# A change to a kernel

A Trainium2 kernel in raw Bass. Each change is traced through the code before it is run; then its result is given, and at the end why.

## The inputs

The reference program's inputs, by name, type and shape:

~~~text
L0_attn_x: float32 [8, 256, 256]
L0_attn_Wq: float32 [256, 256]
L0_attn_bq: float32 [256]
L0_attn_Wk: float32 [64, 256]
L0_attn_bk: float32 [64]
L0_attn_Wv: float32 [64, 256]
L0_attn_bv: float32 [64]
L0_attn_Wo: float32 [256, 256]
L0_attn_bo: float32 [256]
L0_attn_q_gain: float32 [16]
L0_ffn_router_w: float32 [8, 256]
L0_ffn_gate_w: float32 [8, 512, 256]
L0_ffn_up_w: float32 [8, 512, 256]
L0_ffn_down_w: float32 [8, 256, 512]
~~~

## The kernel

This version passes the check below. Parts that the changes do not touch are left out, as marked.

~~~python
from contextlib import ExitStack
import concourse.bass as bass
from concourse import mybir
F32, F16, BF16 = mybir.dt.float32, mybir.dt.float16, mybir.dt.bfloat16
I32 = mybir.dt.int32
ALU, ACT, AX = mybir.AluOpType, mybir.ActivationFunctionType, mybir.AxisListType
P = 128
B, S, D = 8, 256, 256
H, KVH = 16, 4
HD = D // H
E, I = 8, 512
TOP_P = 0.9
LN_EPS = 1e-5
RMS_EPS = 1.1920929e-07
NT = B * S // P
BT = 4
BLK = BT * P
KD = D // P
KI = I // P
QKVW = D + 2 * KVH * HD
QK = H + KVH
G = H // KVH
W3 = KD * I
VW = 3 * HD + 1
XS = 1024.0
WTOP = 14
TANH_C = 0.5 * 2.0 ** -WTOP / XS
H_C = 2.0 ** (-3 - 1 - 2 * WTOP - 20)
CF_C = 0.5 * 2.0 ** (3 - WTOP)
MASKED = -64.0
RANGES = {"fp": (0, 31), "wp": (3, 7), "ff": (4, 35), "ap": (8, 23), "qk": (9, 24), "a3": (10, 25), "hd": (12, 27),
          "pw": (13, 28), "os": (14, 29), "op": (15, 30), "st": (24, 35)}
CUTS = sorted({n for a, b in RANGES.values() for n in (a, b + 1) if n >= 4} | {5, 7})
RUNS = list(zip(CUTS, CUTS[1:]))
def active(n):
    return {f for f, (a, b) in RANGES.items() if a <= n <= b}
class Lane:
    def __init__(self, sem, stage, labels, extra=0):
        self.sem, self.labels = sem, labels
        self.first = RANGES[stage][0]
        self.per = len(labels)
        self.credit = self.per + extra
    def inc(self, instr, label):
        assert label in self.labels
        instr.then_inc(self.sem, 1)
    def value(self, n, label):
        return self.per * (n - self.first + 1) + self.labels.index(label) + 1
    def wait(self, eng, n, label):
        eng.wait_ge(self.sem, self.value(n, label))
BANK_USES = [
# ... lines 51 to 64 left out
USE = {"qk": 0, "op.tp": 1, "pw": 2, "sc0": 3, "fp.tp": 4, "pt0": 6, "a3": 7, "op.mm": 8, "pv0": 9, "sc1": 10,
       "fp.lg": 11, "pt1": 12}
def build(nc, d):
    with ExitStack() as ctx:
        def sb(name, shape, dt):
            return ctx.enter_context(nc.sbuf_tensor(name, shape, dt))
        def sem(name):
            return ctx.enter_context(nc.semaphore(name))
        X = sb("X", [P, NT, D], F32)
        W = sb("W", [P, E, 2, 3, W3], F16)
        room = sb("room", [P, 3 * W3], F32)
        stage = room[:, :].rearrange("p (j w) -> p j w", j=3)
        NP3 = 3 * G * P
        P32 = room[:, 0:NP3].rearrange("p (b g k) -> p b g k", b=3, g=G)
        PH, PL = (room[:, NP3 + j * NP3 // 2:NP3 + (j + 1) * NP3 // 2].bitcast(F16).rearrange(
            "p (b g k) -> p b g k", b=3, g=G) for j in range(2))
        XS16 = sb("XS16", [P, 2, 2, KD, BT, P], F16)
        HS = sb("HS", [P, 2, 2, KI, BLK], F16)
        TS = sb("TS", [P, 2, BLK], F32)
        H32 = sb("H32", [P, 2, BLK], F32)
        WT = sb("WT", [P, NT // BT, BT, E], F32)
        WTC = sb("WTC", [P, 2, BT], F32)
        MXW = sb("MXW", [P, 3], F32)
        MAW = sb("MAW", [P, 3], F32)
        PEW = sb("PEW", [P, 3], F32)
        SCW = sb("SCW", [P, 3], F32)
        GUD = sb("GUD", [P, 1], F32)
        TSC = sb("TSC", [P, E, 1], F32)
        CF = sb("CF", [P, E, 1], F32)
        RW = sb("RW", [P, KD, E], F32)
        WQKV = sb("WQKV", [P, KD, QKVW], F32)
        WO = sb("WO", [P, KD, D], F32)
        BQKV = sb("BQKV", [P, QKVW], F32)
        BO = sb("BO", [P, D], F32)
        GN = sb("GN", [P, H], F32)
        AG = sb("AG", [P, KVH, G], F32)
        SGN = sb("SGN", [P, H], F32)
        COS = sb("COS", [P, 2, HD // 2], F32)
        SIN = sb("SIN", [P, 2, HD // 2], F32)
        NSIN = sb("NSIN", [P, 2, HD // 2], F32)
        ident = sb("ident", [P, P], F32)
        ident16 = sb("ident16", [P, P], F16)
        MB = sb("MB", [P, G, P], F16)
        LOW = sb("LOW", [P, E, E], F32)
        MH = sb("MH", [P, QK], F32)
        LN = {k: (sb(f"ST{k}", [P, 6], F32), sb(f"MV{k}", [P, 2], F32), sb(f"VE{k}", [P, 1], F32),
                  sb(f"RS{k}", [P, 1], F32), sb(f"XN{k}", [P, D], F32), sb(f"XT{k}", [P, KD, P], F32))
              for k in ("f", "a")}
        NM = sb("NM", [P, 1], F32)
        EX = sb("EX", [P, E], F32)
        ES = sb("ES", [P, 1], F32)
        EC = sb("EC", [P, 1], F32)
        PR = sb("PR", [P, E], F32)
        EQ = sb("EQ", [P, E, E], F32)
        GT = sb("GT", [P, E, E], F32)
        CUM = sb("CUM", [P, E], F32)
        QKV = sb("QKV", [P, QKVW], F32)
        SQ = sb("SQ", [P, QK * HD], F32)
        SS = sb("SS", [P, QK], F32)
        MS = sb("MS", [P, QK], F32)
        RR = sb("RR", [P, QK], F32)
        QN = sb("QN", [P, QK * HD], F32)
        RA = sb("RA", [P, QK * HD], F32)
        RB = sb("RB", [P, QK, 2, HD // 2], F32)
        QS = sb("QS", [P, H, 4, HD], F16)
        KS = sb("KS", [P, KVH, 2, 4, HD], F16)
        VR = sb("VR", [P, 2, KVH, HD], F32)
        VS = sb("VS", [P, 3, 2, KVH, VW], BF16)
        QT = sb("QT", [P, 2, 2, H // 2, P], F16)
        KT = sb("KT", [P, 2, KVH, 2, 2, P], F16)
        MX = sb("MX", [P, 2, G], F32)
        NB = sb("NB", [P, 2, G], F32)
        RC = sb("RC", [P, 2 * G], F32)
        RD = sb("RD", [P, 2 * G, HD], F32)
        OB = sb("OB", [P, 2, 2, KVH, G * HD], F32)
        OS = sb("OS", [P, D], F32)
        OT = sb("OT", [P, KD, P], F32)
        GB = [ctx.enter_context(nc.psum_tensor(f"G{i}", [P, BLK], F32)) for i in range(2)]
        UB = [ctx.enter_context(nc.psum_tensor(f"U{i}", [P, BLK], F32)) for i in range(2)]
        YB = ctx.enter_context(nc.psum_tensor("YB", [P, BLK], F32))
        BA, BB, BC = (ctx.enter_context(nc.psum_tensor(f"B{c}", [P, BLK], F32)) for c in "ABC")
# ... lines 146 to 152 left out
        items = range(2)
        L = {}
        for name, stage_, labels in [
# ... lines 156 to 158 left out
            ("p_ap", "ap", ["tp"]), ("p_qk", "qk", ["qkv"]), ("p_a3", "a3", ["qt", "kt"]),
            ("p_hd", "hd", ["sa0", "sb0", "pt0.0", "pt0.1", "pt0.2", "pv0", "sa1", "sb1", "pt1.0", "pt1.1", "pt1.2"]),
            ("p_pw", "pw", ["pv"]), ("p_op", "op", ["tp", "mm"]),
            ("a_ff", "ff", [f"{s}{i}" for i in range(8) for s in ("tanh", "hi")]),
            ("a_xt", "fp", ["xt"]), ("a_rt", "fp", ["ex"]),
            ("a_wp", "wp", [f"hi{x}.{j}" for x in items for j in range(3)]),
            ("a_ap", "ap", ["xt"]), ("a_a3", "a3", ["qhi", "khi0", "khi1", "qe"]),
            ("a_hd", "hd", [f"{s}{x}.{i}" for x in items for s, c in (("e", 8), ("h", 3)) for i in range(c)]),
            ("a_op", "op", ["ot"]),
            ("v_ff", "ff", [f"{s}{i}" for i in range(8) for s in ("t", "h")]),
            ("v_y", "ff", [f"y{i}" for i in range(8)]), ("v_wc", "ff", ["wc0", "wc1"]),
            ("v_ln", "fp", ["stats", "aggr", "eps", "xn"]), ("v_sp", "fp", ["xh", "xl"]),
            ("v_rt", "fp", ["mx", "rc", "p", "eq", "gt", "cum", "wt"]),
            ("v_wp", "wp", [f"{s}{x}" for x in items for s in ("mx.0.", "mx.1.", "mx.2.", "cl", "pe", "rc", "sc", "tsc", "gu", "cf", "lo.0.", "lo.1.", "lo.2.")]),
            ("v_al", "ap", ["stats", "aggr", "eps", "xn"]),
            ("v_qk", "qk", ["qb", "ss", "ms"]),
            ("v_a3", "a3", ["qn", "rb0", "rb1", "r", "qlo", "klo0", "klo1", "ke0", "ke1"]),
            ("v_hd", "hd", ["mx0.0", "mx0.1", "nb0.0", "mx0.2", "nb0.1", "l0.0", "l0.1", "l0.2", "rc0", "rd0", "ob0",
                            "mx1.0", "mx1.1", "nb1.0", "mx1.2", "nb1.1", "l1.0", "l1.1", "l1.2"]),
            ("v_pw", "pw", ["rc", "rd", "ob"]), ("v_op", "op", ["ad"]),
            ("g_ff", "ff", [f"lo{i}" for i in range(8)]),
            ("g_ln", "fp", ["rs"]), ("g_rt", "fp", ["eq", "b", "bp"]), ("g_wp", "wp", ["ar0", "ar1"]),
            ("g_al", "ap", ["rs", "bo"]), ("g_qk", "qk", ["sq", "rr", "sg", "v1", "r1", "v2", "r2", "v3"]), ("g_a3", "a3", ["ra"]),
            ("g_os", "os", ["os"]),
            ("g_hd", "hd", ["k0.0", "k0.1", "k1.0", "k1.1"]),
        ]:
            extra = {"p_y": 4, "v_y": 4, "a_wp": 3, "v_wp": 13, "g_wp": 1}.get(name, 0)
            L[name] = Lane(sem(name), stage_, labels, extra)
        def give_credit(eng, prefix):
            for name, lane in L.items():
                if name.startswith(prefix):
                    eng.sem_inc(lane.sem, lane.credit)
        def wait_apart(lane, eng, n, label):
            lane.wait(eng, n, label)
            if not isinstance(n, int):
                eng.sem_inc(s_apart, 1)
        def steps(eng, body):
            for a, b in RUNS:
                if b - a == 1:
                    body(a, active(a))
                else:
                    with eng.Fori(a, b) as n:
                        body(n, active(a))
        def blk(n):
            return ((n - 4) // BT) % (NT // BT)
        def xpar(n):
            return (n // BT + 1) % 2
        def bank_ready(eng, n, act, use, banks="ABC"):
# ... lines 207 to 226 left out
        def pe_gu(eng, n, act, i):
            h, m = divmod(i, 4)
            e = (n % 4) * 2 + h
            if i == 0:
                L["v_sp"].wait(eng, n - 1 if "fp" in act else 31, "xl")
            if i % 4 == 0 and "wp" in act:
                L["a_wp"].wait(eng, n if h else n - 1, f"hi{1 - h}.2")
                L["v_wp"].wait(eng, n if h else n - 1, f"lo.2.{1 - h}")
            if i < 2:
                L["v_ff"].wait(eng, n - 1, f"h{i + 6}")
            else:
                L["v_ff"].wait(eng, n, f"h{i - 2}")
# ... lines 239 to 247 left out
        def pe_y(eng, n, i):
# ... lines 249 to 253 left out
            elif i == 4:
                L["a_ff"].wait(eng, n, "hi3")
            L["v_y"].wait(eng, n - 1 if i == 0 else n, f"y{(i - 1) % 8}")
            if isinstance(n, int) and n == 4:
                L["a_rt"].wait(eng, 3, "ex")
# ... lines 259 to 269 left out
        def pe_tp(eng, lane, ready, n, k_, bank, c):
            L[ready].wait(eng, n, "xn")
            for k in range(KD):
                mm = eng.transpose(bank[:, c + k * P:c + (k + 1) * P], LN[k_][4][:, k * P:(k + 1) * P], ident[:, :])
            L[lane].inc(mm, "tp")
        def pe_lg(eng, n, bank):
            L["a_xt"].wait(eng, n, "xt")
            for k in range(KD):
                mm = eng.matmul(bank[:, 0:E], LN["f"][5][:, k, :], RW[:, k, :], start=(k == 0), stop=(k == KD - 1))
            L["p_lg"].inc(mm, "lg")
        def pe_qkv(eng, n, act):
            bank_ready(eng, n, act, "qk")
            L["a_ap"].wait(eng, n - 1, "xt")
            for k in range(KD):
                mm = eng.matmul(BA[:, 0:QKVW], LN["a"][5][:, k, :], WQKV[:, k, :], start=(k == 0), stop=(k == KD - 1))
            L["p_qk"].inc(mm, "qkv")
# ... lines 286 to 318 left out
        def pe_pt(eng, n, act, it):
            for b, bank in enumerate((BA, BB, BC)):
                if b == 0:
                    L["g_hd"].wait(eng, n, f"k{it}.0")
                elif b == 1:
                    L["a_hd"].wait(eng, n, f"e{it}.7")
                else:
                    L["g_hd"].wait(eng, n, f"k{it}.1")
                bank_ready(eng, n, act, f"pt{it}", "ABC"[b])
                for g in range(G):
                    mm = eng.transpose(bank[:, g * P:(g + 1) * P], P32[:, b, g, :], ident[:, :])
                L["p_hd"].inc(mm, f"pt{it}.{b}")
# ... lines 331 to 345 left out
        def pe_op_tp(eng, n, act):
            bank_ready(eng, n, act, "op.tp")
            L["g_os"].wait(eng, n - 1, "os")
            for k in range(KD):
                mm = eng.transpose(BB[:, k * P:(k + 1) * P], OS[:, k * P:(k + 1) * P], ident[:, :])
            L["p_op"].inc(mm, "tp")
        def pe_op_mm(eng, n, act):
            if "a3" not in act:
                bank_ready(eng, n, act, "op.mm")
            L["a_op"].wait(eng, n, "ot")
            for k in range(KD):
                mm = eng.matmul(BB[:, D:2 * D], OT[:, k, :], WO[:, k, :], start=(k == 0), stop=(k == KD - 1))
            L["p_op"].inc(mm, "mm")
# ... lines 359 to 393 left out
        def act_tanh(eng, n, i):
            e = (n % 4) * 2 + i // 4
            L["p_gu"].wait(eng, n, f"gu{i}")
            wait_apart(L["v_ff"], eng, n - 1 if i < 2 else n, f"h{(i - 2) % 8}")
            L["a_ff"].inc(eng.activation(TS[:, i % 2, :], GB[i % 2][:, :], ACT.Tanh, scale=TSC[:, e, :]), f"tanh{i}")
        def act_hi(eng, n, i):
            h, m = divmod(i, 4)
            L["v_ff"].wait(eng, n, f"h{i}")
            if m == 0:
                L["p_y"].wait(eng, n if h else n - 1, "y3" if h else "y7")
            L["a_ff"].inc(eng.activation(HS[:, h, 0, m, :], H32[:, i % 2, :], ACT.Copy), f"hi{i}")
        def act_xt(eng, n, bank=None, both=False):
            L["p_fp"].wait(eng, n, "tp")
            if both:
                L["p_ap"].wait(eng, n, "tp")
            L["v_sp"].wait(eng, n - 1, "xl")
            L["p_lg"].wait(eng, n - 1, "lg")
            L["a_xt"].inc(eng.activation(LN["f"][5][:, :, :].rearrange("p a b -> p (a b)"),
                                         (BA if bank is None else bank)[:, 0:D], ACT.Copy), "xt")
        def act_rt(eng, n, bank):
            L["p_lg"].wait(eng, n, "lg")
            L["v_rt"].wait(eng, n, "mx")
            L["a_rt"].inc(eng.activation(EX[:, :], bank[:, 0:E], ACT.Exp, bias=NM[:, 0:1], accum_out=ES[:, 0:1]), "ex")
        def act_wp(eng, n, x, js):
            e = 2 * (n - 4) + 1 + x
            wait_apart(L["v_wp"], eng, n, f"sc{x}")
            for j in js:
                L["a_wp"].inc(eng.activation(W[:, e, 0, j, :], stage[:, j, :], ACT.Copy, scale=SCW[:, j:j + 1]), f"hi{x}.{j}")
        def act_exps(eng, n, it, qt, heads):
            kv = 2 * (n % 2) + it
            L["v_hd"].wait(eng, n, f"nb{it}.{qt}")
            wait_apart(L["p_hd"], eng, n if it else n - 1, "pt0.2" if it else "pt1.2")
            for g in heads:
                if qt == 0:
                    s, p = BA[:, g * P:(g + 1) * P], P32[:, 0, g, :]
                else:
                    s = (BB, BC)[g // 2][:, (g % 2) * 2 * P:(g % 2 + 1) * 2 * P].rearrange("p (a b) -> p a b", a=2)
                    p = P32[:, 1:3, g, :]
                L["a_hd"].inc(eng.activation(p, s, ACT.Exp, bias=NB[:, qt, g:g + 1], scale=AG[:, kv, g:g + 1]),
                              f"e{it}.{qt * G + g}")
        def act_ph(eng, n, it):
            L["p_hd" if it else "p_pw"].wait(eng, n, "pv0" if it else "pv")
            for b, bank in enumerate((BA, BB, BC)):
                L["p_hd"].wait(eng, n, f"pt{it}.{b}")
                L["a_hd"].inc(eng.activation(PH[:, b, :, :].rearrange("p a b -> p (a b)"), bank[:, :], ACT.Copy), f"h{it}.{b}")
        def act_ap_xt(eng, n):
            L["p_ap"].wait(eng, n, "tp")
            L["p_qk"].wait(eng, n, "qkv") if not isinstance(n, int) or n > 8 else None
            L["a_ap"].inc(eng.activation(LN["a"][5][:, :, :].rearrange("p a b -> p (a b)"), BA[:, D:2 * D], ACT.Copy), "xt")
        def act_a3_hi(eng, n):
            L["v_a3"].wait(eng, n, "r")
            L["p_a3"].wait(eng, n - 1, "kt")
            q = RA[:, 0:H * HD].rearrange("p (h c) -> p h c", c=HD)
            k = RA[:, H * HD:].rearrange("p (h c) -> p h c", c=HD)
            L["a_a3"].inc(eng.activation(QS[:, :, 0:4:2, :], q.unsqueeze(2).broadcast_to([P, H, 2, HD]), ACT.Copy), "qhi")
            for s in range(2):
                L["a_a3"].inc(eng.activation(KS[:, :, :, s, :], k.unsqueeze(2).broadcast_to([P, KVH, 2, HD]), ACT.Copy), f"khi{s}")
        def act_qe(eng, n):
            wait_apart(L["p_a3"], eng, n, "qt")
            L["a_a3"].inc(eng.activation(QT[:, ((n - 10) // 2) % 2, n % 2, :, :].rearrange("p a b -> p (a b)"),
                                         BA[:, :].bitcast(F16), ACT.Copy), "qe")
        def act_ot(eng, n):
            L["p_op"].wait(eng, n, "tp")
            L["p_op"].wait(eng, n - 1, "mm")
            L["a_op"].inc(eng.activation(OT[:, :, :].rearrange("p a b -> p (a b)"), BB[:, 0:D], ACT.Copy), "ot")
        def act_body(eng, n, act):
            first = isinstance(n, int) and n == 4
            last = isinstance(n, int) and n == 7
            for p in range(16):
# ... lines 463 to 473 left out
                if p == 2 and "a3" in act:
                    act_a3_hi(eng, n)
                if p in (4, 12) and "wp" in act and not (last and p == 12):
                    act_wp(eng, n, p // 8, (0, 1))
                if p in (4, 12) and "hd" in act:
                    act_exps(eng, n, p // 8, 1, (0, 1))
                if p == 5 and "fp" in act:
                    act_xt(eng, n, both="ap" in act)
                if p == 5 and "ap" in act:
                    act_ap_xt(eng, n)
                if p in (5, 13) and "wp" in act and not (last and p == 13):
                    act_wp(eng, n, p // 8, (2,))
                if p in (7, 15) and "hd" in act:
                    act_ph(eng, n, p // 8)
                if p == 9 and "a3" in act:
# ... lines 489 to 493 left out
        def dve_t(eng, n, i):
            L["a_ff"].wait(eng, n, f"tanh{i}")
            L["v_ff"].inc(eng.scalar_tensor_tensor(TS[:, i % 2, :], TS[:, i % 2, :], 1.0, GB[i % 2][:, :],
                                                   ALU.add, ALU.mult), f"t{i}")
        def dve_h(eng, n, i):
            L["v_ff"].wait(eng, n, f"t{i}")
            m, j = (n, i - 2) if i >= 2 else (n - 1, i + 6)
            L["a_ff"].wait(eng, m, f"hi{j}")
            L["g_ff"].wait(eng, m, f"lo{j}")
            L["v_ff"].inc(eng.scalar_tensor_tensor(H32[:, i % 2, :], TS[:, i % 2, :], H_C, UB[i % 2][:, :],
                                                   ALU.mult, ALU.mult), f"h{i}")
        def dve_wc(eng, n, act, h):
            e = (n % 4) * 2 + h
            if h == 0:
                L["v_rt"].wait(eng, n - 1 if "fp" in act else 31, "wt")
            L["v_y"].wait(eng, n if h else n - 1, "y3" if h else "y7")
            L["v_wc"].inc(eng.tensor_tensor(WTC[:, h, :], WT[:, blk(n), :, e], CF[:, e, :].broadcast_to([P, BT]),
                                            ALU.mult), f"wc{h}")
        def dve_y(eng, n, i):
            h, m = divmod(i, 4)
            L["p_y"].wait(eng, n, f"y{i}")
            L["v_y"].wait(eng, n - 1 if h == 0 else n, f"y{(i + 4) % 8}")
            L["v_wc"].wait(eng, n - 1 if h == 0 else n, f"wc{1 - h}")
            b = blk(n) if h else blk(n - 1)
            x = X[:, b * BT + m, :]
            L["v_y"].inc(eng.scalar_tensor_tensor(x, YB[:, 0:D], WTC[:, 1 - h, m:m + 1], x, ALU.mult, ALU.add), f"y{i}")
        def dve_ln(eng, n, lane, k, t):
            ST, MV, VE, _, _, _ = LN[k]
            L[lane].inc(eng.bn_stats(ST[:, :], X[:, t, :]), "stats")
            wait_apart(L[lane], eng, n, "stats")
            L[lane].inc(eng.bn_aggr(MV[:, :], ST[:, :]), "aggr")
            L[lane].wait(eng, n, "aggr")
            L[lane].inc(eng.tensor_scalar(VE[:, :], MV[:, 1:2], LN_EPS, None, ALU.add), "eps")
        def dve_xn(eng, n, lane, glane, k, t, free):
            _, MV, _, RS, XN, _ = LN[k]
            L[glane].wait(eng, n, "rs")
            L[free].wait(eng, n - 1, "tp")
            L[lane].inc(eng.tensor_scalar(XN[:, :], X[:, t, :], MV[:, 0:1], RS[:, 0:1], ALU.subtract, ALU.mult), "xn")
        def dve_split(eng, n):
            XT = LN["f"][5]
            par, c = (n // BT) % 2, n % BT
            L["a_xt"].wait(eng, n, "xt")
            L["p_gu"].wait(eng, n - 1, "gu7") if not (isinstance(n, int) and n < 5) else None
            L["v_sp"].inc(eng.tensor_scalar(XS16[:, par, 0, :, c, :], XT[:, :, :], XS, None, ALU.mult), "xh")
            L["v_sp"].wait(eng, n, "xh")
            L["v_sp"].inc(eng.scalar_tensor_tensor(XS16[:, par, 1, :, c, :], XT[:, :, :], XS, XS16[:, par, 0, :, c, :],
                                                   ALU.mult, ALU.subtract), "xl")
        def dve_rt1(eng, n, bank):
            L["p_lg"].wait(eng, n, "lg")
            L["v_rt"].inc(eng.tensor_reduce(NM[:, :], bank[:, 0:E], AX.X, ALU.max, negate=True), "mx")
        def dve_rt2(eng, n):
            L["a_rt"].wait(eng, n, "ex")
            L["v_rt"].inc(eng.reciprocal(EC[:, :], ES[:, :]), "rc")
            L["v_rt"].wait(eng, n, "rc")
            L["v_rt"].inc(eng.tensor_scalar(PR[:, :], EX[:, :], EC[:, 0:1], None, ALU.mult), "p")
            L["v_rt"].wait(eng, n, "p")
            pf = PR[:, :].unsqueeze(1).broadcast_to([P, E, E])
            pe = PR[:, :].unsqueeze(2).broadcast_to([P, E, E])
            L["v_rt"].inc(eng.tensor_tensor(EQ[:, :, :], pf, pe, ALU.is_equal), "eq")
            L["v_rt"].inc(eng.tensor_tensor(GT[:, :, :], pf, pe, ALU.is_gt), "gt")
        def dve_rt3(eng, n):
            L["g_rt"].wait(eng, n, "bp")
            L["v_rt"].inc(eng.tensor_reduce(CUM[:, :], EQ[:, :, :], AX.X, ALU.add), "cum")
            L["v_rt"].wait(eng, n, "cum")
            L["v_rt"].inc(eng.scalar_tensor_tensor(WT[:, (n // BT) % (NT // BT), n % BT, :], CUM[:, :], TOP_P, PR[:, :],
                                                   ALU.is_le, ALU.mult), "wt")
        def dve_mx(eng, n, x, js):
            e = 2 * (n - 4) + 1 + x
            for j in js:
                eng.wait_ge(s_w[j], 16 * (e + 1))
                L["v_wp"].inc(eng.tensor_reduce(MXW[:, j:j + 1], stage[:, j, :], AX.X, ALU.max,
                                                apply_absolute_value=True), f"mx.{j}.{x}")
        def dve_scale(eng, n, x):
            e = 2 * (n - 4) + 1 + x
            L["g_wp"].wait(eng, n, f"ar{x}")
            L["v_wp"].inc(eng.tensor_scalar(MAW[:, :], MAW[:, :], 1e-30, None, ALU.max), f"cl{x}")
            L["v_wp"].wait(eng, n, f"cl{x}")
            L["v_wp"].inc(eng.tensor_scalar(PEW[:, :].bitcast(I32), MAW[:, :].bitcast(I32), 0x7F800000, None,
                                            ALU.bitwise_and), f"pe{x}")
            L["v_wp"].wait(eng, n, f"pe{x}")
            L["v_wp"].inc(eng.reciprocal(SCW[:, :], PEW[:, :]), f"rc{x}")
            L["v_wp"].wait(eng, n, f"rc{x}")
            L["v_wp"].inc(eng.tensor_scalar(SCW[:, :], SCW[:, :], 2.0 ** WTOP, None, ALU.mult), f"sc{x}")
            L["v_wp"].inc(eng.tensor_scalar(TSC[:, e, :], PEW[:, 0:1], TANH_C, None, ALU.mult), f"tsc{x}")
            L["v_wp"].inc(eng.tensor_tensor(GUD[:, :], PEW[:, 0:1], PEW[:, 1:2], ALU.mult), f"gu{x}")
            L["v_wp"].wait(eng, n, f"gu{x}")
            L["v_wp"].inc(eng.tensor_scalar(CF[:, e, :], GUD[:, :], PEW[:, 2:3], CF_C, ALU.mult, ALU.mult), f"cf{x}")
        def dve_wlo(eng, n, x, js):
            e = 2 * (n - 4) + 1 + x
            for j in js:
                L["a_wp"].wait(eng, n, f"hi{x}.{j}")
                L["v_wp"].inc(eng.scalar_tensor_tensor(W[:, e, 1, j, :], stage[:, j, :], SCW[:, j:j + 1], W[:, e, 0, j, :],
                                                       ALU.mult, ALU.subtract), f"lo.{j}.{x}")
        def dve_qb(eng, n):
            L["p_qk"].wait(eng, n, "qkv")
            L["g_qk"].wait(eng, n - 1, "v3")
            L["v_qk"].inc(eng.tensor_tensor(QKV[:, :], BA[:, 0:QKVW], BQKV[:, :], ALU.add), "qb")
        def dve_ss(eng, n):
            L["g_qk"].wait(eng, n, "sq")
            L["v_qk"].inc(eng.tensor_reduce(SS[:, :], SQ[:, :].rearrange("p (h c) -> p h c", c=HD), AX.X, ALU.add), "ss")
            L["v_qk"].wait(eng, n, "ss")
            L["v_qk"].inc(eng.tensor_scalar(MS[:, :], SS[:, :], 1.0 / HD, RMS_EPS, ALU.mult, ALU.add), "ms")
        def dve_qn(eng, n):
            L["g_qk"].wait(eng, n - 1, "sg")
            L["v_a3"].inc(eng.tensor_tensor(QN[:, :].rearrange("p (h c) -> p h c", c=HD),
                                            QKV[:, 0:QK * HD].rearrange("p (h c) -> p h c", c=HD),
                                            RR[:, :].unsqueeze(2).broadcast_to([P, QK, HD]), ALU.mult), "qn")
        def dve_rb(eng, n, a):
            L["v_a3"].wait(eng, n, "qn")
            q4 = QN[:, :].rearrange("p (h a c) -> p h a c", a=2, c=HD // 2)
            table = (SIN, NSIN)[a]
            L["v_a3"].inc(eng.tensor_tensor(RB[:, :, a, :], q4[:, :, 1 - a, :],
                                            table[:, n % 2, :].unsqueeze(1).broadcast_to([P, QK, HD // 2]), ALU.mult), f"rb{a}")
        def dve_r(eng, n):
            L["v_a3"].wait(eng, n, "rb1")
            L["g_a3"].wait(eng, n, "ra")
            L["v_a3"].inc(eng.tensor_tensor(RA[:, :], RA[:, :], RB[:, :, :, :].rearrange("p h a c -> p (h a c)"), ALU.add), "r")
        def dve_a3_lo(eng, n):
            q = RA[:, 0:H * HD].rearrange("p (h c) -> p h c", c=HD)
            k = RA[:, H * HD:].rearrange("p (h c) -> p h c", c=HD)
            L["a_a3"].wait(eng, n, "qhi")
            L["v_a3"].inc(eng.tensor_tensor(QS[:, :, 1:4:2, :], q.unsqueeze(2).broadcast_to([P, H, 2, HD]),
                                            QS[:, :, 0:4:2, :], ALU.subtract), "qlo")
            L["a_a3"].wait(eng, n, "khi1")
            for s in range(2):
                L["v_a3"].inc(eng.tensor_tensor(KS[:, :, :, 2 + s, :], k.unsqueeze(2).broadcast_to([P, KVH, 2, HD]),
                                                KS[:, :, :, s, :], ALU.subtract), f"klo{s}")
        def dve_ke(eng, n, act):
            L["p_a3"].wait(eng, n, "kt")
            if "op" in act:
                L["p_op"].wait(eng, n, "mm")
            b16 = BB[:, :].bitcast(F16)[:, 0:KVH * P].rearrange("p (a b) -> p a b", a=KVH)
            par, t = ((n - 10) // 2) % 2, n % 2
            for h in range(2):
                lo, hi = h * P // 2, (h + 1) * P // 2
                L["v_a3"].inc(eng.tensor_copy(KT[lo:hi, par, :, h, t, :], b16[lo:hi, :, :]), f"ke{h}")
        def dve_max(eng, n, it):
            kv = 2 * (n % 2) + it
            def top(j):
                x = (BA[:, :].rearrange("p (g k) -> p g k", g=G) if j == 0 else
                     (BB, BC)[j - 1][:, :].rearrange("p (g k) -> p g k", g=2))
                out = MX[:, 0, :] if j == 0 else MX[:, 1, 2 * j - 2:2 * j]
                L["v_hd"].inc(eng.tensor_reduce(out, x, AX.X, ALU.max), f"mx{it}.{j}")
            def bias(qt, label):
                L["v_hd"].wait(eng, n, label)
                L["a_hd"].wait(eng, n if it else n - 1, f"e{1 - it}.{7 if qt else 3}")
                L["v_hd"].inc(eng.scalar_tensor_tensor(NB[:, qt, :], MX[:, qt, :], -1.0, AG[:, kv, :], ALU.mult, ALU.mult),
                              f"nb{it}.{qt}")
            L["p_hd"].wait(eng, n, f"sa{it}")
            top(0)
            L["p_hd"].wait(eng, n, f"sb{it}")
            top(1)
            bias(0, f"mx{it}.0")
            top(2)
            bias(1, f"mx{it}.2")
        def dve_pl(eng, n, it, bs):
            for b in bs:
                L["a_hd"].wait(eng, n, f"h{it}.{b}")
                L["v_hd"].inc(eng.tensor_tensor(PL[:, b, :, :].rearrange("p a b -> p (a b)"), (BA, BB, BC)[b][:, :],
                                                PH[:, b, :, :].rearrange("p a b -> p (a b)"), ALU.subtract), f"l{it}.{b}")
        def dve_sum(eng, n, lane, sfx, plane, plabel):
            o = BC[:, 0:2 * G * VW].rearrange("p (g c) -> p g c", c=VW)
            L[plane].wait(eng, n, plabel)
            L[lane].inc(eng.reciprocal(RC[:, :], o[:, :, VW - 1]), f"rc{sfx}")
            L[lane].inc(eng.tensor_reduce(RD[:, :, :], o[:, :, 0:3 * HD].rearrange("p g (s c) -> p g c s", s=3), AX.X, ALU.add),
                        f"rd{sfx}")
        def dve_ob(eng, n, lane, sfx, m, kv):
            L[lane].wait(eng, n, f"rd{sfx}")
            L[lane].inc(eng.tensor_tensor(OB[:, ((m - 12) // 2) % 2, :, kv, :].rearrange("p t (g c) -> p t g c", c=HD),
                                          RD[:, :, :].rearrange("p (t g) c -> p t g c", t=2),
                                          RC[:, :].rearrange("p (t g) -> p t g", t=2).unsqueeze(3).broadcast_to([P, 2, G, HD]),
                                          ALU.mult), f"ob{sfx}")
        def dve_op(eng, n):
            L["p_op"].wait(eng, n, "mm")
            L["g_al"].wait(eng, n - 7, "bo")
            x = X[:, n - 15, :]
            L["v_op"].inc(eng.tensor_tensor(x, BB[:, D:2 * D], x, ALU.add), "ad")
        def dve_fp_ready(eng, n, act):
            if isinstance(n, int) and n < 5:
                eng.wait_ge(s_x0 if n < 4 else s_x1, 16 if n < 4 else 16 * (NT // BT - 1))
            if not isinstance(n, int) and "op" in act or isinstance(n, int) and n > 15:
                L["v_op"].wait(eng, n - 1, "ad")
        def dve_body(eng, n, act):
            first = isinstance(n, int) and n == 4
            last = isinstance(n, int) and n == 7
            for p in range(16):
# ... lines 680 to 692 left out
                    dve_sum(eng, n, "v_pw", "", "p_pw", "pv")
                if p == 2 and "a3" in act:
                    dve_r(eng, n)
                if p in (3, 11) and "hd" in act:
                    dve_max(eng, n, p // 8)
                if p == 3 and not first or p == 11:
                    dve_y(eng, n, i)
                if p == 3 and "ap" in act:
                    dve_xn(eng, n, "v_al", "g_al", "a", n - 8, "p_ap")
                if p == 5 and "a3" in act:
# ... lines 703 to 715 left out
                if p == 10 and "hd" in act:
                    dve_sum(eng, n, "v_hd", "0", "p_hd", "pv0")
                if p == 14 and "fp" in act:
                    dve_rt1(eng, n, BA)
                    dve_rt2(eng, n)
                if "wp" in act and not (last and p > 8):
                    if p in (1, 9):
                        dve_mx(eng, n, p // 8, (0, 1))
                    if p in (3, 11):
                        dve_mx(eng, n, p // 8, (2,))
                        dve_scale(eng, n, p // 8)
                    if p in (5, 13):
                        dve_wlo(eng, n, p // 8, (0, 1))
                    if p in (7, 15):
                        dve_wlo(eng, n, p // 8, (2,))
                if first and p < 8 and p % 2 == 0:
                    dve_rt1(eng, i, (BA, BB, BC, YB)[i])
                if first and p < 8 and p % 2 == 1:
                    dve_rt2(eng, i)
                    dve_rt3(eng, i)
                if p % 2 == 0:
                    if i > 0 and i not in (2, 6) and not (first and i < 5):
                        dve_y(eng, n, i - 1)
                    if p == 2 and "ap" in act:
                        L["v_y"].wait(eng, n, "y0")
                        dve_ln(eng, n, "v_al", "a", n - 8)
                    dve_t(eng, n, i)
# ... lines 743 to 754 left out
        def pool_lo(eng, n, i):
            h, m = divmod(i, 4)
            L["a_ff"].wait(eng, n, f"hi{i}")
            L["g_ff"].inc(eng.tensor_tensor(HS[:, h, 1, m, :], H32[:, i % 2, :], HS[:, h, 0, m, :], ALU.subtract), f"lo{i}")
        def pool_rs(eng, n, vlane, glane, k):
            _, _, VE, RS, _, _ = LN[k]
            L[vlane].wait(eng, n, "eps")
            L[glane].inc(eng.tensor_tensor(RS[:, :], VE[:, :], MH[:, 0:1], ALU.pow), "rs")
        def pool_rank(eng, n):
            L["v_rt"].wait(eng, n, "gt")
            L["g_rt"].inc(eng.tensor_tensor(EQ[:, :, :], EQ[:, :, :], LOW[:, :, :], ALU.mult), "eq")
            L["g_rt"].wait(eng, n, "eq")
            L["g_rt"].inc(eng.tensor_tensor(EQ[:, :, :], EQ[:, :, :], GT[:, :, :], ALU.add), "b")
            L["g_rt"].wait(eng, n, "b")
            L["g_rt"].inc(eng.tensor_tensor(EQ[:, :, :], EQ[:, :, :], PR[:, :].unsqueeze(1).broadcast_to([P, E, E]), ALU.mult), "bp")
        def pool_wp(eng, n, x):
            wait_apart(L["v_wp"], eng, n, f"mx.2.{x}")
            L["g_wp"].inc(eng.partition_all_reduce(MAW[:, :], MXW[:, :], P, bass.bass_isa.ReduceOp.max), f"ar{x}")
        def pool_bo(eng, n):
            wait_apart(L["v_al"], eng, n, "xn")
            x = X[:, n - 8, :]
            L["g_al"].inc(eng.tensor_tensor(x, x, BO[:, :], ALU.add), "bo")
        def pool_sq(eng, n):
            L["v_qk"].wait(eng, n, "qb")
            L["g_qk"].inc(eng.tensor_tensor(SQ[:, :], QKV[:, 0:QK * HD], QKV[:, 0:QK * HD], ALU.mult), "sq")
        def pool_rr(eng, n):
            L["v_qk"].wait(eng, n, "ms")
            L["g_qk"].inc(eng.tensor_tensor(RR[:, :], MS[:, :], MH[:, :], ALU.pow), "rr")
            L["g_qk"].wait(eng, n, "rr")
            L["g_qk"].inc(eng.tensor_tensor(RR[:, 0:H], RR[:, 0:H], SGN[:, :], ALU.mult), "sg")
        def pool_ra(eng, n):
            L["v_a3"].wait(eng, n, "qn")
            L["v_a3"].wait(eng, n - 1, "klo1")
            L["a_a3"].wait(eng, n - 1, "khi1")
            c8 = HD // 2
            L["g_a3"].inc(eng.tensor_tensor(RA[:, :].rearrange("p (h c) -> p h c", c=c8), QN[:, :].rearrange("p (h c) -> p h c", c=c8),
                                            COS[:, n % 2, :].unsqueeze(1).broadcast_to([P, 2 * QK, c8]), ALU.mult), "ra")
        def pool_v(eng, n):
            v = QKV[:, QK * HD:].rearrange("p (h c) -> p h c", c=HD)
            vs = VS[:, ((n - 9) // 2) % 3, (n + 1) % 2, :, :]
            L["g_qk"].inc(eng.tensor_copy(vs[:, :, 0:HD], v), "v1")
            wait_apart(L["g_qk"], eng, n, "v1")
            L["g_qk"].inc(eng.tensor_tensor(VR[:, 0, :, :], v, vs[:, :, 0:HD], ALU.subtract), "r1")
            L["g_qk"].wait(eng, n, "r1")
            L["g_qk"].inc(eng.tensor_copy(vs[:, :, HD:2 * HD], VR[:, 0, :, :]), "v2")
            wait_apart(L["g_qk"], eng, n, "v2")
            L["g_qk"].inc(eng.tensor_tensor(VR[:, 1, :, :], VR[:, 0, :, :], vs[:, :, HD:2 * HD], ALU.subtract), "r2")
            L["g_qk"].wait(eng, n, "r2")
            L["g_qk"].inc(eng.tensor_copy(vs[:, :, 2 * HD:3 * HD], VR[:, 1, :, :]), "v3")
        def pool_mask(eng, n, it, j):
            b, e = ((0, 3), (2, 7))[j]
            wait_apart(L["a_hd"], eng, n, f"e{it}.{e}")
            L["g_hd"].inc(eng.affine_select(out=P32[:, b, :, :], in_=P32[:, b, :, :], compare_op=ALU.is_ge, fill=0.0,
                                            base=0, pattern=[[0, G], [-1, P]], channel_multiplier=1), f"k{it}.{j}")
        def pool_os(eng, n, act):
            L["v_pw"].wait(eng, n if "pw" in act else 28, "ob")
            if "op" in act:
                L["p_op"].wait(eng, n, "tp")
            L["g_os"].inc(eng.tensor_copy(OS[:, :], OB[:, ((n - 14) // 2) % 2, n % 2, :, :].rearrange("p a b -> p (a b)")), "os")
        def pool_body(eng, n, act):
            first = isinstance(n, int) and n == 4
            last = isinstance(n, int) and n == 7
            for p in range(16):
                i = p // 2
                if p == 0 and "fp" in act:
                    pool_rs(eng, n, "v_ln", "g_ln", "f")
                if p == 1 and "a3" in act:
                    pool_ra(eng, n)
                if p in (3, 11) and "wp" in act and not (last and p == 11):
                    pool_wp(eng, n, p // 8)
                if p == 2 and "ap" in act:
                    pool_rs(eng, n, "v_al", "g_al", "a")
                if p == 4 and "os" in act:
# ... lines 828 to 848 left out
        def _(eng):
            xt = d["x"].rearrange("(n p) d -> p n d", p=P)
            eng.dma_start(X[:, 0:BT, :], xt[:, 0:BT, :]).then_inc(s_x0, 16)
            def load_expert(e):
                for j, w in enumerate(("gate", "up", "down")):
                    eng.dma_start(stage[:, j, :], d[w][e]).then_inc(s_w[j], 16)
            load_expert(0)
            for b in range(1, NT // BT):
                eng.dma_start(X[:, b * BT:(b + 1) * BT, :], xt[:, b * BT:(b + 1) * BT, :]).then_inc(s_x1, 16)
            for e in range(1, E):
                n, x = (e - 1) // 2 + 4 - e % 2, e % 2
                for j, w in enumerate(("gate", "up", "down")):
                    L["v_wp"].wait(eng, n, f"lo.{j}.{x}")
                    eng.dma_start(stage[:, j, :], d[w][e]).then_inc(s_w[j], 16)
            def store(n, t):
                L["v_y"].wait(eng, n, "y3")
                eng.dma_start(d["out"][t, :, :], X[:, t, :]).then_inc(s_st, 16)
            for a, b in RUNS:
# ... lines 867 to 872 left out
            for t in range(NT - BT, NT):
                L["v_y"].wait(eng, 36, "y3")
                eng.dma_start(d["out"][t, :, :], X[:, t, :]).then_inc(s_st, 16)
            eng.wait_ge(s_st, 16 * NT)
        @block.gpsimd
        def _(eng):
# ... lines 879 to 891 left out
            for n in range(4):
                pool_rs(eng, n, "v_ln", "g_ln", "f")
                if n == 1:
                    pool_wp(eng, 3, 1)
            eng.affine_select(out=MB[:, :, :], in_=MB[:, :, :], compare_op=ALU.is_ge, fill=MASKED, base=0,
                              pattern=[[0, G], [-1, P]], channel_multiplier=1).then_inc(s_i2, 1)
            eng.memset(KT[:, :, :, :, :, :], 0.0).then_inc(s_i2, 1)
            eng.memset(VS[:, :, :, :, :], 1.0).then_inc(s_i2, 1)
# ... lines 900 to 925 left out
        def _(eng):
            give_credit(eng, "v_")
            eng.wait_ge(s_i1, N_I1)
            for n in range(5):
# ... lines 930 to 933 left out
                    dve_scale(eng, 3, 1)
                if n > 0:
                    dve_split(eng, n - 1)
                if n == 3:
                    dve_wlo(eng, 3, 1, range(2))
                if n < 4:
                    dve_xn(eng, n, "v_ln", "g_ln", "f", n, "p_fp")
                if n == 1:
                    dve_mx(eng, 3, 1, range(3))
            dve_wlo(eng, 3, 1, (2,))
            eng.wait_ge(s_aw, 16 * 11)
            eng.tensor_scalar(SGN[:, :], GN[:, :], 0.0, 2.0, ALU.is_ge, ALU.mult).then_inc(s_ag, 1)
            eng.tensor_scalar(NSIN[:, :, :], SIN[:, :, :], -1.0, None, ALU.mult).then_inc(s_ag, 1)
            eng.wait_ge(s_ag, 1)
            eng.tensor_scalar(SGN[:, :], SGN[:, :], -1.0, None, ALU.add).then_inc(s_ag, 1)
            eng.wait_ge(s_ag, 3)
            eng.scalar_tensor_tensor(AG[:, :, :].rearrange("p a b -> p (a b)"), GN[:, :], float(HD) ** -0.5, SGN[:, :],
                                     ALU.mult, ALU.mult).then_inc(s_ag, 1)
            eng.wait_ge(s_ag, 4)
            steps(eng, lambda n, act: dve_body(eng, n, act))
# ... lines 954 to 956 left out
        def _(eng):
            give_credit(eng, "p_")
            eng.wait_ge(s_i1, N_I1)
            eng.wait_ge(s_rw, 16)
            for n in range(4):
                if n > 1:
                    L["a_xt"].wait(eng, n - 2, "xt")
                pe_tp(eng, "p_fp", "v_ln", n, "f", GB[n % 2], 0)
                pe_lg(eng, n, (BA, BB, BC, YB)[n])
            steps(eng, lambda n, act: pe_body(eng, n, act))
            for m in range(4):
                pe_y(eng, 36, m)
def kernel(**inputs):
# ... lines 970 to 972 left out
    def ktile(w):
        return np.ascontiguousarray(w.T.reshape(-1, P, w.shape[0]).transpose(1, 0, 2))
    def experts(w):
        return np.ascontiguousarray(np.stack([ktile(w[e]).reshape(P, -1) for e in range(E)]))
# ... lines 977 to 991 left out
    aps = {k: nc.dram_tensor(f"in_{k}", v.shape, mybir.dt.from_np(v.dtype), kind="ExternalInput").ap()
           for k, v in arrays.items()}
    aps["out"] = nc.dram_tensor("out_y", (NT, P, D), F32, kind="ExternalOutput").ap()
# ... lines 995 to 998 left out
~~~

## The check

Each version is built for the chip and then run in the instruction-level simulator with its race detector on. The run must end, and the outputs must be finite and agree with the reference within bounds. A version can fail by a data race, a semaphore race, a deadlock, NaN or inf, wrong values, a read of memory that it has not written, or a refusal by the build. The simulator fills memory that was never written with NaN and refuses most reads of bytes that still belong to an earlier tile. The race detector takes semaphore waits and drains, with what follows from them, as order. Queue order serves between TensorE's matmuls and transposes, except in the row-tile case below; on another engine it does not order a compute instruction's write after an earlier compute instruction's read, whatever the distance. It also counts as data races, when nothing orders them, two engines on one PSUM bank and 32-partition quadrant, reads included; two matmuls from different row tiles of one tiling mode into one bank and quadrant; and two Pool instructions in which different Q7 cores both read or both write the same 16 partitions, the cores being counted from each operand's start partition. A wait on an engine's compute instruction covers its earlier compute instructions. Most reads of SBUF or PSUM bytes last written under another tensor's name are refused, padding included.

## Change 1, to the kernel above

~~~diff
--- before.py
+++ after.py
@@ -161,7 +161,7 @@
             ("p_pw", "pw", ["pv"]), ("p_op", "op", ["tp", "mm"]),
             ("a_ff", "ff", [f"{s}{i}" for i in range(8) for s in ("tanh", "hi")]),
             ("a_xt", "fp", ["xt"]), ("a_rt", "fp", ["ex"]),
-            ("a_wp", "wp", [f"hi{x}.{j}" for x in items for j in range(3)]),
+            ("a_wp", "wp", [f"{s}{x}.{j}" for x in items for s, j in (("hi", 0), ("sc", 0), ("hi", 1), ("sc", 1), ("hi", 2))]),
             ("a_ap", "ap", ["xt"]), ("a_a3", "a3", ["qhi", "khi0", "khi1", "qe"]),
             ("a_hd", "hd", [f"{s}{x}.{i}" for x in items for s, c in (("e", 8), ("h", 3)) for i in range(c)]),
             ("a_op", "op", ["ot"]),
@@ -169,7 +169,7 @@
             ("v_y", "ff", [f"y{i}" for i in range(8)]), ("v_wc", "ff", ["wc0", "wc1"]),
             ("v_ln", "fp", ["stats", "aggr", "eps", "xn"]), ("v_sp", "fp", ["xh", "xl"]),
             ("v_rt", "fp", ["mx", "rc", "p", "eq", "gt", "cum", "wt"]),
-            ("v_wp", "wp", [f"{s}{x}" for x in items for s in ("mx.0.", "mx.1.", "mx.2.", "cl", "pe", "rc", "sc", "tsc", "gu", "cf", "lo.0.", "lo.1.", "lo.2.")]),
+            ("v_wp", "wp", [f"{s}{x}" for x in items for s in ("mx.0.", "mx.1.", "mx.2.", "cl", "pe", "rc", "sc", "tsc", "gu", "cf", "lo.2.")]),
             ("v_al", "ap", ["stats", "aggr", "eps", "xn"]),
             ("v_qk", "qk", ["qb", "ss", "ms"]),
             ("v_a3", "a3", ["qn", "rb0", "rb1", "r", "qlo", "klo0", "klo1", "ke0", "ke1"]),
@@ -177,12 +177,12 @@
                             "mx1.0", "mx1.1", "nb1.0", "mx1.2", "nb1.1", "l1.0", "l1.1", "l1.2"]),
             ("v_pw", "pw", ["rc", "rd", "ob"]), ("v_op", "op", ["ad"]),
             ("g_ff", "ff", [f"lo{i}" for i in range(8)]),
-            ("g_ln", "fp", ["rs"]), ("g_rt", "fp", ["eq", "b", "bp"]), ("g_wp", "wp", ["ar0", "ar1"]),
+            ("g_ln", "fp", ["rs"]), ("g_rt", "fp", ["eq", "b", "bp"]), ("g_wp", "wp", [f"{s}{x}" for x in items for s in ("ar", "lo.0.", "lo.1.")]),
             ("g_al", "ap", ["rs", "bo"]), ("g_qk", "qk", ["sq", "rr", "sg", "v1", "r1", "v2", "r2", "v3"]), ("g_a3", "a3", ["ra"]),
             ("g_os", "os", ["os"]),
             ("g_hd", "hd", ["k0.0", "k0.1", "k1.0", "k1.1"]),
         ]:
-            extra = {"p_y": 4, "v_y": 4, "a_wp": 3, "v_wp": 13, "g_wp": 1}.get(name, 0)
+            extra = {"p_y": 4, "v_y": 4, "a_wp": 5, "v_wp": 11, "g_wp": 3}.get(name, 0)
             L[name] = Lane(sem(name), stage_, labels, extra)
         def give_credit(eng, prefix):
             for name, lane in L.items():
@@ -232,6 +232,7 @@
             if i % 4 == 0 and "wp" in act:
                 L["a_wp"].wait(eng, n if h else n - 1, f"hi{1 - h}.2")
                 L["v_wp"].wait(eng, n if h else n - 1, f"lo.2.{1 - h}")
+                L["g_wp"].wait(eng, n if h else n - 1, f"lo.1.{1 - h}")
             if i < 2:
                 L["v_ff"].wait(eng, n - 1, f"h{i + 6}")
             else:
@@ -419,6 +420,8 @@
             wait_apart(L["v_wp"], eng, n, f"sc{x}")
             for j in js:
                 L["a_wp"].inc(eng.activation(W[:, e, 0, j, :], stage[:, j, :], ACT.Copy, scale=SCW[:, j:j + 1]), f"hi{x}.{j}")
+                if j < 2:
+                    L["a_wp"].inc(eng.activation(stage[:, j, :], stage[:, j, :], ACT.Copy, scale=SCW[:, j:j + 1]), f"sc{x}.{j}")
         def act_exps(eng, n, it, qt, heads):
             kv = 2 * (n % 2) + it
             L["v_hd"].wait(eng, n, f"nb{it}.{qt}")
@@ -474,7 +477,7 @@
                 if p == 2 and "a3" in act:
                     act_a3_hi(eng, n)
                 if p in (4, 12) and "wp" in act and not (last and p == 12):
-                    act_wp(eng, n, p // 8, (0, 1))
+                    act_wp(eng, n, p // 8, (0,))
                 if p in (4, 12) and "hd" in act:
                     act_exps(eng, n, p // 8, 1, (0, 1))
                 if p == 5 and "fp" in act:
@@ -482,7 +485,7 @@
                 if p == 5 and "ap" in act:
                     act_ap_xt(eng, n)
                 if p in (5, 13) and "wp" in act and not (last and p == 13):
-                    act_wp(eng, n, p // 8, (2,))
+                    act_wp(eng, n, p // 8, (1, 2))
                 if p in (7, 15) and "hd" in act:
                     act_ph(eng, n, p // 8)
                 if p == 9 and "a3" in act:
@@ -578,12 +581,11 @@
             L["v_wp"].inc(eng.tensor_tensor(GUD[:, :], PEW[:, 0:1], PEW[:, 1:2], ALU.mult), f"gu{x}")
             L["v_wp"].wait(eng, n, f"gu{x}")
             L["v_wp"].inc(eng.tensor_scalar(CF[:, e, :], GUD[:, :], PEW[:, 2:3], CF_C, ALU.mult, ALU.mult), f"cf{x}")
-        def dve_wlo(eng, n, x, js):
+        def dve_wlo(eng, n, x):
             e = 2 * (n - 4) + 1 + x
-            for j in js:
-                L["a_wp"].wait(eng, n, f"hi{x}.{j}")
-                L["v_wp"].inc(eng.scalar_tensor_tensor(W[:, e, 1, j, :], stage[:, j, :], SCW[:, j:j + 1], W[:, e, 0, j, :],
-                                                       ALU.mult, ALU.subtract), f"lo.{j}.{x}")
+            L["a_wp"].wait(eng, n, f"hi{x}.2")
+            L["v_wp"].inc(eng.scalar_tensor_tensor(W[:, e, 1, 2, :], stage[:, 2, :], SCW[:, 2:3], W[:, e, 0, 2, :],
+                                                   ALU.mult, ALU.subtract), f"lo.2.{x}")
         def dve_qb(eng, n):
             L["p_qk"].wait(eng, n, "qkv")
             L["g_qk"].wait(eng, n - 1, "v3")
@@ -627,7 +629,7 @@
             for h in range(2):
                 lo, hi = h * P // 2, (h + 1) * P // 2
                 L["v_a3"].inc(eng.tensor_copy(KT[lo:hi, par, :, h, t, :], b16[lo:hi, :, :]), f"ke{h}")
-        def dve_max(eng, n, it):
+        def dve_max(eng, n, it, qt):
             kv = 2 * (n % 2) + it
             def top(j):
                 x = (BA[:, :].rearrange("p (g k) -> p g k", g=G) if j == 0 else
@@ -639,13 +641,15 @@
                 L["a_hd"].wait(eng, n if it else n - 1, f"e{1 - it}.{7 if qt else 3}")
                 L["v_hd"].inc(eng.scalar_tensor_tensor(NB[:, qt, :], MX[:, qt, :], -1.0, AG[:, kv, :], ALU.mult, ALU.mult),
                               f"nb{it}.{qt}")
-            L["p_hd"].wait(eng, n, f"sa{it}")
-            top(0)
-            L["p_hd"].wait(eng, n, f"sb{it}")
-            top(1)
-            bias(0, f"mx{it}.0")
-            top(2)
-            bias(1, f"mx{it}.2")
+            if qt == 0:
+                L["p_hd"].wait(eng, n, f"sa{it}")
+                top(0)
+                L["p_hd"].wait(eng, n, f"sb{it}")
+                top(1)
+                bias(0, f"mx{it}.0")
+            else:
+                top(2)
+                bias(1, f"mx{it}.2")
         def dve_pl(eng, n, it, bs):
             for b in bs:
                 L["a_hd"].wait(eng, n, f"h{it}.{b}")
@@ -693,10 +697,13 @@
                     dve_sum(eng, n, "v_pw", "", "p_pw", "pv")
                 if p == 2 and "a3" in act:
                     dve_r(eng, n)
-                if p in (3, 11) and "hd" in act:
-                    dve_max(eng, n, p // 8)
-                if p == 3 and not first or p == 11:
-                    dve_y(eng, n, i)
+                if p in (3, 11):
+                    if "hd" in act:
+                        dve_max(eng, n, p // 8, 0)
+                    if not (first and p == 3):
+                        dve_y(eng, n, i)
+                    if "hd" in act:
+                        dve_max(eng, n, p // 8, 1)
                 if p == 3 and "ap" in act:
                     dve_xn(eng, n, "v_al", "g_al", "a", n - 8, "p_ap")
                 if p == 5 and "a3" in act:
@@ -718,16 +725,13 @@
                 if p == 14 and "fp" in act:
                     dve_rt1(eng, n, BA)
                     dve_rt2(eng, n)
-                if "wp" in act and not (last and p > 8):
-                    if p in (1, 9):
-                        dve_mx(eng, n, p // 8, (0, 1))
-                    if p in (3, 11):
-                        dve_mx(eng, n, p // 8, (2,))
+                if "wp" in act and not (last and p > 7):
+                    if p % 8 in (0, 1, 2):
+                        dve_mx(eng, n, p // 8, (p % 8,))
+                    if p % 8 == 4:
                         dve_scale(eng, n, p // 8)
-                    if p in (5, 13):
-                        dve_wlo(eng, n, p // 8, (0, 1))
-                    if p in (7, 15):
-                        dve_wlo(eng, n, p // 8, (2,))
+                    if p % 8 == 7:
+                        dve_wlo(eng, n, p // 8)
                 if first and p < 8 and p % 2 == 0:
                     dve_rt1(eng, i, (BA, BB, BC, YB)[i])
                 if first and p < 8 and p % 2 == 1:
@@ -770,6 +774,10 @@
         def pool_wp(eng, n, x):
             wait_apart(L["v_wp"], eng, n, f"mx.2.{x}")
             L["g_wp"].inc(eng.partition_all_reduce(MAW[:, :], MXW[:, :], P, bass.bass_isa.ReduceOp.max), f"ar{x}")
+        def pool_wlo(eng, n, x, j):
+            e = 2 * (n - 4) + 1 + x
+            L["a_wp"].wait(eng, n, f"sc{x}.{j}")
+            L["g_wp"].inc(eng.tensor_tensor(W[:, e, 1, j, :], stage[:, j, :], W[:, e, 0, j, :], ALU.subtract), f"lo.{j}.{x}")
         def pool_bo(eng, n):
             wait_apart(L["v_al"], eng, n, "xn")
             x = X[:, n - 8, :]
@@ -820,8 +828,11 @@
                     pool_rs(eng, n, "v_ln", "g_ln", "f")
                 if p == 1 and "a3" in act:
                     pool_ra(eng, n)
-                if p in (3, 11) and "wp" in act and not (last and p == 11):
-                    pool_wp(eng, n, p // 8)
+                if "wp" in act and not (last and p > 7):
+                    if p % 8 == 3:
+                        pool_wp(eng, n, p // 8)
+                    if p % 8 in (5, 6):
+                        pool_wlo(eng, n, p // 8, p % 8 - 5)
                 if p == 2 and "ap" in act:
                     pool_rs(eng, n, "v_al", "g_al", "a")
                 if p == 4 and "os" in act:
@@ -858,7 +869,7 @@
             for e in range(1, E):
                 n, x = (e - 1) // 2 + 4 - e % 2, e % 2
                 for j, w in enumerate(("gate", "up", "down")):
-                    L["v_wp"].wait(eng, n, f"lo.{j}.{x}")
+                    L["g_wp" if j < 2 else "v_wp"].wait(eng, n, f"lo.{j}.{x}")
                     eng.dma_start(stage[:, j, :], d[w][e]).then_inc(s_w[j], 16)
             def store(n, t):
                 L["v_y"].wait(eng, n, "y3")
@@ -893,6 +904,8 @@
                 pool_rs(eng, n, "v_ln", "g_ln", "f")
                 if n == 1:
                     pool_wp(eng, 3, 1)
+            for j in range(2):
+                pool_wlo(eng, 3, 1, j)
             eng.affine_select(out=MB[:, :, :], in_=MB[:, :, :], compare_op=ALU.is_ge, fill=MASKED, base=0,
                               pattern=[[0, G], [-1, P]], channel_multiplier=1).then_inc(s_i2, 1)
             eng.memset(KT[:, :, :, :, :, :], 0.0).then_inc(s_i2, 1)
@@ -934,13 +947,11 @@
                     dve_scale(eng, 3, 1)
                 if n > 0:
                     dve_split(eng, n - 1)
-                if n == 3:
-                    dve_wlo(eng, 3, 1, range(2))
                 if n < 4:
                     dve_xn(eng, n, "v_ln", "g_ln", "f", n, "p_fp")
                 if n == 1:
                     dve_mx(eng, 3, 1, range(3))
-            dve_wlo(eng, 3, 1, (2,))
+            dve_wlo(eng, 3, 1)
             eng.wait_ge(s_aw, 16 * 11)
             eng.tensor_scalar(SGN[:, :], GN[:, :], 0.0, 2.0, ALU.is_ge, ALU.mult).then_inc(s_ag, 1)
             eng.tensor_scalar(NSIN[:, :, :], SIN[:, :, :], -1.0, None, ALU.mult).then_inc(s_ag, 1)
~~~

### Trace

1. The diff in order.
   - Lane `a_wp`: labels per item become hi0, sc0, hi1, sc1, hi2.
   - Lane `v_wp`: loses lo.0 and lo.1, leaving 11 labels per item.
   - Lane `g_wp`: becomes ar, lo.0, lo.1 per item. The extras become 5, 11 and 3.
   - `pe_gu`: adds a `g_wp` wait on lo.1.
   - `act_wp`: after each hi with j < 2, an in-place scale of `stage[:, j, :]`.
   - `act_body`: j groups become (0,) and (1, 2).
   - `dve_wlo`: keeps only j = 2.
   - `dve_max`: split by qt, with `dve_y` between the halves.
   - `dve_body`: mx at phases 0, 1, 2, scale at 4, lo.2 at 7.
   - Pool: new `pool_wlo` for j = 0, 1 at phases 5 and 6, and after the Pool prologue.
   - Load DMA: waits on `g_wp` for j < 2.
   - DVE prologue: `dve_wlo` only after the loop.

2. Do the lane counts fit? `value` is per*(n-3+1)+index+1.
   - `a_wp`: per = 10, credit 15. At n = 3, hi1.0 has index 5, so its value is 16, the first increment after the credit. sc1.0 is 17, hi1.1 is 18, sc1.1 is 19 and hi1.2 is 20. At n = 4, hi0.0 is 21.
   - `v_wp`: per = 22, credit 33. At n = 3, mx.0.1 is 22+11+1 = 34.
   - `g_wp`: per = 6, credit 9. At n = 3, ar1 is 10, lo.0.1 is 11 and lo.1.1 is 12. At n = 4, ar0 is 13.
   
   Issue order agrees with label order in each function: `act_wp` gives hi0, sc0, then hi1, sc1, hi2. Pool gives ar at 3, lo.0 at 5, lo.1 at 6. At n = 7 only item 0 runs (`last and p > 7`), matching e = 7. The counts hold.

3. Are the loads ordered after every use of `stage`? For e = 1, n = 3 and x = 1, so the j = 0 load waits `g_wp` >= 11. For e = 2, n = 4 and x = 0, lo.0.0 is 14. For e = 7, n = 6 and x = 1, lo.0.1 is 6*4+5 = 29. `pool_wlo` waits `a_wp` sc{x}.j, which covers the earlier hi{x}.j. `act_wp` waited `v_wp` sc{x}, which covers all the mx reads. For j = 2 the `v_wp` lo.2 wait follows hi{x}.2. The loads are protected.

4. Does PE see the low gate and up weights? The removed DVE lo.0 and lo.1 were covered by the lo.2 wait. The new line `L["g_wp"].wait(eng, n if h else n - 1, f"lo.1.{1 - h}")` covers Pool's lo.0 and lo.1. At n = 4, h = 0 it asks for 12, expert 0. At h = 1 it asks for 6*2+3 = 15, expert 1. At n = 7, h = 1 it asks for item 0 of n = 7, expert 7. From n = 8 the weights were all awaited already. Parts of `pe_gu` are left out, but these printed waits suffice.

5. Are the small tiles still safe? `MXW` is overwritten by DVE for the next expert after `s_w[j]`. That load follows lo.{j}, which is later on Pool than the all-reduce for j < 2; for j = 2, lo.2 follows the scale, which follows ar. `SCW` is rewritten by rc{x} of the next item. ACT's reads precede hi{x}.2, and `dve_wlo` waits for that. DVE's own lo.2 read is covered by the later wait on cl. `PEW` gets the same cover. This closes.

6. Is the Pool subtraction legal and right? Its operands are SBUF fp32 stage, fp16 hi and fp16 output, all over 128 partitions, and no PSUM is involved. `SCW` is a power of two, 2^WTOP over a masked exponent, so scaling fp32 in place loses nothing in the normal range. scaled minus hi equals the former stage*SCW - hi. Max is taken before scaling, ordered through v_wp sc. The values agree.

7. Does anything read the in-place scaled bytes too early? `room` is also `P32`, `PH` and `PL`, but those start at n = 12 while wp ends at 7. DVE's lo.2 reads slice 2, which is not scaled in place. No other reader appears.

8. What lies between the two new neighbours on ACT? The lines are
   `eng.activation(W[:, e, 0, j, :], stage[:, j, :], ACT.Copy, ...)` with inc hi{x}.{j}, and directly
   `eng.activation(stage[:, j, :], stage[:, j, :], ACT.Copy, ...)` with inc sc{x}.{j}.
   The first reads 4096 bytes per partition of `stage[:, j, :]`, and the second writes those same bytes. For n = 4, x = 0, j = 0: hi0.0 raises `a_wp` to 21 and sc0.0 to 22, and no instruction on ACT waits for 21 between them. The only wait in `act_wp` is `wait_apart(L["v_wp"], eng, n, f"sc{x}")`, ahead of the loop, and it says nothing about hi.

9. Could some other rule order that write after the read? Under the check, between compute instructions, queue order on an engine other than TensorE does not order a write after an earlier read. The Trainium skill on ScalarE says back-to-back ACTIVATEs overlap by about 93 ns, so the first need not be finished when the second starts. No drain is issued, and no third engine's wait on hi{x}.j leads back to ACT here. `pool_wlo` waits only on the later sc. The second ACTIVATE therefore has no path from the first one's completion.

10. Is the surrounding code built to that rule? `dve_wc` waits `v_y` y3 or y7 before overwriting `WTC`, which DVE's own `dve_y` read. In `dve_ln` the wait on stats also covers the previous xn read of `MV`. So an own-engine overwrite is guarded by a completion wait there, and the new pair has none. It occurs for j = 0 and j = 1 of each expert converted by `act_wp`; at j = 1, hi0.1 (23) and sc0.1 (24) again have no wait between.

11. Can the moved work deadlock? Within an item: mx.2 at DVE phase 2, ar at Pool 3, scale at DVE 4, hi0/sc0 at ACT 4, hi1/sc1/hi2 at ACT 5, Pool lo at 5 and 6, DVE lo.2 at 7, PE next half. Each depends on an earlier phase, or on the same phase of another engine. In the prologue Pool waits `a_wp` 17 and 19. The ACT prologue is left out and is not guessed at. `pe_body` and parts of `pe_y` are left out, so the `dve_y` placement between `dve_max` halves cannot be fully followed. The printed waits show no cycle: top(2) needs only the earlier sb wait, and `dve_y` needs p_y, v_y and v_wc.

12. Weighing: counts, loads, PE coverage and arithmetic close. The finding is the unguarded write-after-read on `stage[:, j, :]` by two consecutive ACT instructions. It is present on every schedule, from the first expert on, as soon as `act_wp` handles j = 0. Values would probably still be right, as both stream the same elements in order, but the race detector should report the pair first. The forecast is a data race.

Verdict before the run: it fails with a data race (chance of passing: 7 in 100).

### Result

The version passed the check.

## Why change 1 passed

A near version deadlocked:

~~~text
DeadlockException: Deadlock detected!
simulate(): machine quiescent with 53 timeline(s) still parked — deadlock:
  core 0 I-102: parked on SemWait { wait: SyncWait { sync_type: semaphore, id: 131, ant_name: Some("v_y"), wait_mode: sem_ge_imm, wait_value: Some(172), wait_reg: None }, receive_overhead_ns: 0 }
  core 0 I-1831: parked on SemWait { wait: SyncWait { sync_type: semaphore, id: 130, ant_name: Some("v_ff"), wait_mode: sem_ge_imm, wait_value: Some(74), wait_reg: None }, receive_overhead_ns: 4 }
[cut]
~~~

From that version to this one:

~~~diff
--- before.py
+++ after.py
@@ -726,5 +726,5 @@
                     dve_rt1(eng, n, BA)
                     dve_rt2(eng, n)
-                if "wp" in act and not (last and p > 8):
+                if "wp" in act and not (last and p > 7):
                     if p % 8 in (0, 1, 2):
                         dve_mx(eng, n, p // 8, (p % 8,))
@@ -829,5 +829,5 @@
                 if p == 1 and "a3" in act:
                     pool_ra(eng, n)
-                if "wp" in act and not (last and p > 8):
+                if "wp" in act and not (last and p > 7):
                     if p % 8 == 3:
                         pool_wp(eng, n, p // 8)
~~~

The easiest place to break was the last block. `dve_mx` now starts at `p % 8 == 0`, so the second item's first reduction sits at p = 8. The line `if "wp" in act and not (last and p > 7):` skips it at n = 7.

The near version's `p > 8` let it run. Then e = 2*(7-4)+1+1 = 8 and `eng.wait_ge(s_w[j], 16 * (e + 1))` asks for 144, while eight loads give only 128. DVE stops before `dve_t` of i = 4. The message fits: `v_ff` 74 is 16*4+9+1, label h4 of n = 7, and `v_y` 172 is 8*21+4, y3 of n = 24, likely a store. The message does not name the `s_w` wait in its printed part.

The deciding rule is from the code: a wait needs an increment that exists. The phase bound and the load count must agree.

The in-place ACT pair was not reported. A likely reason: `sc{x}.{j}` itself reads each byte of `stage[:, j, :]` before writing it. No message shows how the detector treats this. Later readers and reloads are held by waits on sc and on `g_wp` lo.

On a chip. No chip run of this version is shown, and a pass in the simulator leaves that open.

The trace in hindsight. The forecast in step 12 was wrong. What step 8 states of the code is true: no wait lies between the two instructions. Step 9 took "queue order ... does not order a write after an earlier read" as settling the pair, although the second instruction reads the very elements it writes, `eng.activation(stage[:, j, :], stage[:, j, :], ...)`. The stated rule taken literally did point to a race, and the run did not bear that out.

Step 10's comparison was also weak. `dve_wc` overwrites `WTC` and `bn_aggr` overwrites `MV` without reading them first, so those guards prove nothing about an in-place write.

Step 12 already noted that both instructions stream the same elements in order, but it did not use this against the finding.

Step 2 rightly found that only item 0 runs at n = 7, but neither it nor step 11 worked out what p = 8 would have waited for. Substituting n = 7, x = 1 in `dve_mx` gives 144 against 128, which shows why the bound had to move. The counts in steps 2 to 4 hold.

To carry over. When work moves to an earlier phase of an unrolled schedule, run the last block's guard at the new first phase and compare each wait with the increments that exist. For an in-place instruction behind a reader on ScalarE, check whether it itself reads exactly the elements that the earlier one read and that it writes before calling the pair a race.
